# A change to a kernel

A Trainium2 kernel in raw Bass. Each change is traced through the code before it is run; then its result is given, and at the end why.

## The inputs

From the reference program:

~~~python
kernel_name = 'mk_conv_attn_hybrid_d2_conv_nchw512_r4_bd6749'
~~~

The reference program's inputs, by name, type and shape:

~~~text
x: float32 [8, 128, 56, 56]
L0_conv_qkv_w: float32 [384, 128]
L0_conv_rpb: float32 [16, 13, 13]
L0_conv_proj_w: float32 [128, 128]
L0_conv_proj_b: float32 [128]
L1_attn_Wq: float32 [128, 128]
L1_attn_bq: float32 [128]
L1_attn_Wk: float32 [128, 128]
L1_attn_bk: float32 [128]
L1_attn_Wv: float32 [128, 128]
L1_attn_bv: float32 [128]
L1_attn_Wo: float32 [128, 128]
L1_attn_bo: float32 [128]
L1_ffn_qidx: int32 [128, 128]
L1_ffn_scales: float32 [1024]
L1_ffn_W: float32 [128, 128]
~~~

## The kernel

This version passes the check below. Parts that the changes do not touch are left out, as marked.

~~~python
from contextlib import ExitStack
import numpy as np
import concourse.bass as bass
from concourse import mybir
F32 = mybir.dt.float32
BF16 = mybir.dt.bfloat16
I32 = mybir.dt.int32
ALU = mybir.AluOpType
ACT = mybir.ActivationFunctionType
AX = mybir.AxisListType
P = 128
SIDE = 56
TOK = SIDE * SIDE
BLK = 448
NBLK = TOK // BLK
KSZ = 7
NHEADS = 16
NDIM = P // NHEADS
QI, QJ = 2, 4
WI, WJ = QI + KSZ - 1, QJ + KSZ - 1
KEYS = WI * WJ
UNITS = SIDE // QJ
STRIPS = SIDE // QI
PADJ = KSZ // 2
WIDE = SIDE + 2 * PADJ
VROW = SIDE * 2
MASKED = -1.0e30
ROW_TYPES = [0, 1, 2, STRIPS - 2, STRIPS - 1]
S_BANK = [5, 5, 4]
KPAD = 96
PRIMED = 8
TURN_BANKS = [3, 4, 5, 7]
AHEADS = 8
ADIM = P // AHEADS
GH = 4
GROUPS = AHEADS // GH
CHUNKS = -(-TOK // P)
LAST = TOK - (CHUNKS - 1) * P
Q_PARTS = [0, 1, 2, 0, 1, 0]
K_PARTS = [0, 0, 0, 1, 1, 2]
ROWS = len(Q_PARTS) * ADIM
ROWSM = ROWS + 3
AUNITS = GROUPS * NBLK
QCH = 4
QN = BLK // QCH
MAXES = QCH * GH * NBLK
SPREAD_AT, INVERT_AT, PROJECT_AT, UPDATE_AT, TAIL_DONE = 0, 1, 3, 4, 5
MAX_CHUNKS = 23
def max_steps(c):
    at = (c - MAX_CHUNKS) % CHUNKS
    return range(-(-MAXES * at // CHUNKS), -(-MAXES * (at + 1) // CHUNKS))
FIRST_STEPS = max_steps(0).start
def max_banks(beside):
    last, steps = {}, []
    for m in range(MAXES):
        if not beside:
            bank = m % 6
        elif m < max_steps(TAIL_DONE).start:
            bank = [4, 5][m % 2]
        else:
            bank = [7, 4, 5][(m - max_steps(TAIL_DONE).start) % 3]
        steps.append((bank, last.get(bank)))
        last[bank] = m
    return steps, last
def max_step(m):
    return m // (GH * NBLK), m // NBLK % GH, m % NBLK
OWN = 7
NF4 = [-1.0, -0.6961928009986877, -0.5250730514526367, -0.39491748809814453, -0.28444138169288635,
       -0.18477343022823334, -0.09105003625154495, 0.0, 0.07958029955625534, 0.16093020141124725,
       0.24611230194568634, 0.33791524171829224, 0.44070982933044434, 0.5626170039176941,
       0.7229568362236023, 1.0]
NF4_BLOCK = 16
def shape_constants():
    c = np.zeros((P, 4 * P + GH + 3), np.float32)
    p = np.arange(P)
    c[:, 0:P] = np.eye(P)
    c[:, P:2 * P] = 1.0 / P
    c[:, 2 * P:3 * P] = (p[:, None] // 4 == p[None, :] // 4) / 4.0
    c[:, 3 * P:4 * P] = p[:, None] == 32 * (p[None, :] // 32) + ADIM
    c[:, 4 * P:4 * P + GH] = (p[:, None] % 32) // NDIM == np.arange(GH)[None, :]
    c[:, 4 * P + GH] = 1e-5
    c[:, 4 * P + GH + 1] = 1.0
    return c
def window_row(strip):
    return min(max(QI * strip - KSZ // 2, 0), SIDE - WI)
def first_key(i):
    return min(max(i - KSZ // 2, 0), SIDE - KSZ)
def hybrid_block(nc, images, x, consts, qkv_wT, rpb, proj_wT, proj_b, Wq, bq, Wk, bk, Wv, bv, Wo, bo,
                 qidx, scales, WT, out):
    vT_dram = nc.dram_tensor("vT_padded", (SIDE * WIDE, P), F32, kind="Internal").ap()
    with ExitStack() as ctx:
        def sb(name, shape, dt=F32):
            return ctx.enter_context(nc.sbuf_tensor(name, shape, dt))
        def sem(name):
            return ctx.enter_context(nc.semaphore(name))
        X = sb("X", [P, TOK])
        C = sb("C", [P, consts.shape[1]])
# ... lines 98 to 109 left out
        KP = sb("KP", [P, GROUPS, GH, TOK], BF16)
        stats = sb("stats", [P, NBLK, 6])
        gn = sb("gn", [P, 12])
# ... lines 113 to 119 left out
        arena = sb("arena", [P, 32192])
        def part(at, n, dt=F32):
            v = arena[:, at:at + n]
            return v if dt == F32 else v.bitcast(dt)
        QP = part(0, GROUPS * GH * TOK // 2, BF16).rearrange("p (g t) -> p g t", g=GROUPS)
        q_parts = part(12800, 4704, BF16).rearrange("p (n t) -> p n t", n=3)
        k_parts = part(17504, 4704, BF16).rearrange("p (n t) -> p n t", n=3)
        VA = part(22208, 6400).rearrange("p (c h e) -> p c h e", c=CHUNKS, h=AHEADS)
        PB = part(28608, 3584).rearrange("p (s h t) -> p s h t", s=2, h=GH)
        XN = part(28608, TOK)
        SD, SQ = part(0, TOK), part(12800, TOK)
        q_full, q_rest = part(3200, TOK), part(6400, TOK)
        k_full, k_rest = part(9600, TOK), part(0, TOK)
        Qn = part(0, TOK)
        Kn = part(3136, SIDE * WIDE)
        VTs = part(6608, 28 * P).rearrange("p (c e) -> p c e", c=28)
        QB = part(10192, 2 * UNITS * 32).rearrange("p (s u e) -> p s u e", s=2, u=UNITS)
        KS = part(11088, 2 * WI * WIDE).rearrange("p (s n) -> p s n", s=2)
        SC = part(12080, 2 * UNITS * KEYS).rearrange("p (s u k) -> p s u k", s=2, u=UNITS)
        PT = part(14320, 2 * UNITS * P).rearrange("p (s u e) -> p s u e", s=2, u=UNITS)
        VP = part(17904, 2 * UNITS * P).rearrange("p (s u e) -> p s u e", s=2, u=UNITS)
        SUMS = part(21488, 64).rearrange("p (a s n) -> p a s n", a=2, s=2)
        PVM = part(23280, BLK)
        NM = part(23728, 32).rearrange("p (s n) -> p s n", s=2)
        On = part(23760, TOK)
        W_up, codes = part(1000, P), part(1200, P, I32)
        PS = ctx.enter_context(nc.psum_tensor("PS", [P, 8, 512], F32))
        weights_in = sem("weights_in")
        paced = sem("paced")
        table_filled, table_rows_in, table_cols_in = sem("table_filled"), sem("table_rows_in"), sem("table_cols_in")
        vpad_out = sem("vpad_out")
        setup_dve, setup_pool, setup_pe = sem("setup_dve"), sem("setup_pool"), sem("setup_pe")
        x_in, y_out = sem("x_in"), sem("y_out")
        block_ready = sem("block_ready")
        freed_dve, freed_act = sem("freed_dve"), sem("freed_act")
        dve_chain = sem("dve_chain")
# ... lines 156 to 159 left out
        gn_sd = sem("gn_sd")
        gn_cols = sem("gn_cols")
        vT_out = sem("vT_out")
        keys_strip, queries_strip = sem("keys_strip"), sem("queries_strip")
        scores_in, biased, shifted, exps = sem("scores_in"), sem("biased"), sem("shifted"), sem("exps")
        turned, turned_read = sem("turned"), sem("turned_read")
        values_in = [sem("values_in0"), sem("values_in1")]
        summed, normalised = sem("summed"), sem("normalised")
        pv_in, out_strip = sem("pv_in"), sem("out_strip")
        q_split, k_split, k_chain = sem("q_split"), sem("k_split"), sem("k_chain")
        v_ones = sem("v_ones")
        parts_in = [sem("parts_in0"), sem("parts_in1")]
        max_scores, max_read = sem("max_scores"), sem("max_read")
        max_turned, shift_split, shift_in = sem("max_turned"), sem("shift_split"), sem("shift_in")
        sums_log, sums_inverse = sem("sums_log"), sem("sums_inverse")
        shift_negated = sem("shift_negated")
        row_max_in, shift_chain = sem("row_max_in"), sem("shift_chain")
        st_ready, exp_done, pv_done = sem("st_ready"), sem("exp_done"), sem("pv_done")
        attn_read, sums_spread, attn_normed, attn_proj, x_updated = (
            sem("attn_read"), sem("sums_spread"), sem("attn_normed"), sem("attn_proj"),
            sem("x_updated"))
        GN, NQ, NK, NV, PROJ, M2, V2, AQ, AK, AV, M3, V3, FFN = range(13)
# ... lines 182 to 185 left out
        READY = sum(count.values())
        count[GN] = 1
        freed_base = {s: sum(count[t] for t in range(s) if reader[t] == reader[s]) for s in reader}
        FREED = {e: sum(count[t] for t in reader if reader[t] == e) for e in ("dve", "act")}
        freed = {"dve": freed_dve, "act": freed_act}
        def wait_block(eng, b, stage, j):
            eng.wait_ge(block_ready, b * READY + (ready_base[stage] + j + 1))
        def wait_freed(eng, b, stage, j):
            eng.wait_ge(freed[reader[stage]], b * FREED[reader[stage]] + (freed_base[stage] + j + 1))
        def apart(eng):
            eng.sem_inc(paced, 1)
        def blk(t, j):
            return t[:, j * BLK:(j + 1) * BLK]
        def unit_index(b, unit):
            g, i, d = unit
            return b * AUNITS + (i + (g * NBLK + d))
        def columns(unit):
            g, i, d = unit
            start = i * BLK + d * BLK
            return slice(start, start + BLK) if isinstance(i, int) else bass.ds(start, BLK)
        def unit_queries(unit, h, at=0, n=BLK):
            g, i, d = unit
            start = i * (GH * BLK) + ((d * GH + h) * BLK + at)
            return slice(start, start + n) if isinstance(i, int) else bass.ds(start, n)
        def attention_units(eng, body):
            for g in range(GROUPS):
                def near(i, d):
                    k = g * NBLK + i + d
                    return (k // NBLK, k % NBLK, 0) if 0 <= k < AUNITS else None
                body({d: near(0, d) for d in (-1, 0, 1, 2)})
                with eng.Fori(1, NBLK - 2) as i:
                    body({d: (g, i, d) for d in (-1, 0, 1, 2)})
                for i in (NBLK - 2, NBLK - 1):
                    body({d: near(i, d) for d in (-1, 0, 1, 2)})
        LAST_UNIT = (GROUPS - 1, NBLK - 1, 0)
        block = ctx.enter_context(nc.Block())
        @block.sync
        def _(sp):
            for s in (biased, turned_read, out_strip, pv_in, exp_done, attn_read, x_updated, pv_done):
                sp.sem_inc(s, PRIMED)
            sp.sem_inc(shift_in, 16 * PRIMED)
            def load(dst, src):
                sp.dma_start(dst, src).then_inc(weights_in, 16)
            load(C[:, :], consts)
            load(W_qkv[:, :], qkv_wT)
            load(W_proj[:, :], proj_wT)
            load(W_q[:, :], Wq)
            load(W_k[:, :], Wk)
            load(W_v[:, :], Wv)
            load(W_up, WT)
# ... lines 236 to 269 left out
            sp.wait_ge(vpad_out, 32)
            sp.wait_ge(table_rows_in, 16 * len(ROW_TYPES) * QI * QJ)
            xv = x.rearrange("b c y x -> b c (y x)")
            yv = out.rearrange("b c y x -> b c (y x)")
            def load_values(row, k):
                for ky in range(WI):
                    src = bass.AP(tensor=vT_dram.tensor, offset=(row + ky) * (WIDE * P),
                                  ap=[[P, WJ], [QJ * P, UNITS], [1, P]])
                    sp.dma_start(VP[ky * WJ:(ky + 1) * WJ, k, :, :], src).then_inc(values_in[k], 16)
            with sp.Fori(0, images) as b:
                sp.dma_start(X[:, :], xv[bass.ds(b, 1)].rearrange("b c t -> (b c) t")).then_inc(x_in, 16)
                wait_freed(sp, b, NV, NBLK - 1)
                for r in range(2):
                    src = VTs[SIDE * r:SIDE * (r + 1), :, :]
                    dst = bass.AP(tensor=vT_dram.tensor, offset=(r * WIDE + PADJ) * P,
                                  ap=[[P, SIDE], [2 * WIDE * P, 28], [1, P]])
                    sp.dma_start(dst, src).then_inc(vT_out, 16)
                sp.wait_ge(vT_out, b * 32 + 32)
                sp.wait_ge(pads_zero, b * 3 + 3)
                load_values(window_row(0), 0)
                load_values(window_row(1), 1)
                with sp.Fori(1, STRIPS // 2 - 1) as t:
                    for k in range(2):
                        sp.wait_ge(pv_in, b * STRIPS + (t * 2 + (k - 1 + PRIMED)))
                        apart(sp)
                        load_values(t * 4 + (2 * k - 3), k)
                for k in range(2):
                    s = STRIPS - 2 + k
                    sp.wait_ge(pv_in, b * STRIPS + (s - 1 + PRIMED))
                    load_values(window_row(s), k)
                sp.wait_ge(q_split, b + 1)
                sp.wait_ge(k_split, b + 1)
                for g in range(GROUPS):
                    for h in range(GH):
                        c0 = (g * GH + h) * ADIM
                        for n in range(len(Q_PARTS)):
                            sp.dma_start(QP[n * ADIM:(n + 1) * ADIM, g, :].rearrange(
                                             "p (i h t) -> p i h t", h=GH, t=BLK)[:, :, h, :],
                                         q_parts[c0:c0 + ADIM, Q_PARTS[n], :]).then_inc(parts_in[g], 16)
                            sp.dma_start(KP[n * ADIM:(n + 1) * ADIM, g, h, :],
                                         k_parts[c0:c0 + ADIM, K_PARTS[n], :]).then_inc(parts_in[g], 16)
                def send_shift(g, i):
                    unit = (g, i, 0)
                    for n in range(3):
                        sp.wait_ge(shift_split, unit_index(b, unit) * 3 + (n + 1))
                        sp.dma_start(QP[ROWS + n:ROWS + n + 1, g, unit_queries(unit, 0, n=GH * BLK)]
                                     .rearrange("p (o t) -> p o t", t=QN), shift_parts[:, n, :]
                                     ).then_inc(shift_in, 16)
                for g in range(GROUPS):
                    with sp.Fori(0, NBLK) as i:
                        send_shift(g, i)
                for j in range(NBLK):
                    wait_freed(sp, b, FFN, j)
                    sp.dma_start(yv[bass.ds(b, 1)].rearrange("b c t -> (b c) t")[:, j * BLK:(j + 1) * BLK],
                                 blk(X, j)).then_inc(y_out, 16)
                sp.wait_ge(y_out, b * (16 * NBLK) + 16 * NBLK)
                apart(sp)
        @block.gpsimd
        def _(pool):
            pool.wait_ge(weights_in, 16 * 22)
            nc.gpsimd.memset(KP[96:128, :, :, :], 1.0).then_inc(setup_pool, 1)
            pool.wait_ge(setup_pool, 1)
            with pool.Fori(0, images) as b:
                nc.gpsimd.memset(Kn, 0.0).then_inc(pads_zero, 1)
                pool.wait_ge(pads_zero, b * 3 + 1)
                apart(pool)
                nc.gpsimd.memset(PT[64:96, :, :, :], 0.0).then_inc(pads_zero, 1)
                nc.gpsimd.memset(VP[64:96, :, :, :], 0.0).then_inc(pads_zero, 1)
                pool.wait_ge(pads_zero, b * 3 + 3)
                apart(pool)
                def spread_queries(tok0, k):
                    for i in range(QI):
                        src = Qn[:, bass.ds(tok0 + i * SIDE, SIDE)] if not isinstance(tok0, int) else \
                            Qn[:, tok0 + i * SIDE:tok0 + (i + 1) * SIDE]
                        dst = QB[:, k, :, :].rearrange("p u (h i j) -> p u h i j", h=GH, i=QI)[:, :, :, i, :]
                        src = src.rearrange("p (u o j) -> p u o j", o=1, j=QJ).to_broadcast([P, UNITS, GH, QJ])
                        m = head_mask.rearrange("p (o h a) -> p o h a", o=1, a=1).to_broadcast([P, UNITS, GH, QJ])
                        nc.gpsimd.tensor_tensor(dst, src, m, ALU.mult).then_inc(queries_strip, 1)
                def subtract_max(n, k):
                    pool.wait_ge(biased, (n + 1) * 6 + PRIMED)
                    m = NM[:, k, 0:UNITS].rearrange("p (u o) -> p u o", o=1).to_broadcast([P, UNITS, KEYS])
                    nc.gpsimd.tensor_tensor(SC[:, k, :, :], SC[:, k, :, :], m, ALU.add).then_inc(shifted, 1)
                def normalise(n, k):
                    pool.wait_ge(summed, n * 2 + 2)
                    r = SUMS[:, 1, k, 0:UNITS].rearrange("p (u o) -> p u o", o=1).to_broadcast([P, UNITS, KEYS])
                    nc.gpsimd.tensor_tensor(SC[:, k, :, :], SC[:, k, :, :], r, ALU.mult).then_inc(normalised, 1)
                wait_freed(pool, b, NQ, NBLK - 1)
                apart(pool)
                base = b * STRIPS
                def queries(s, k):
                    if not (isinstance(s, int) and s < 2):
                        pool.wait_ge(scores_in, base + (s - 1))
                    spread_queries(s * (QI * SIDE), k)
                queries(0, 0)
                queries(1, 1)
                with pool.Fori(0, STRIPS // 2 - 1) as t:
                    for k in range(2):
                        subtract_max(base + (t * 2 + k), k)
                        queries(t * 2 + (k + 2), k)
                        normalise(base + (t * 2 + k), k)
                for k in range(2):
                    subtract_max(base + (STRIPS - 2 + k), k)
                    normalise(base + (STRIPS - 2 + k), k)
                wait_freed(pool, b, AK, NBLK - 1)
                apart(pool)
                chain = [0]
                def own(ins):
                    ins.then_inc(k_chain, 1)
                    chain[0] += 1
                    pool.wait_ge(k_chain, b * 3 + chain[0])
                    apart(pool)
                own(nc.gpsimd.tensor_copy(k_parts[:, 0, :], k_full))
                own(nc.gpsimd.tensor_tensor(k_rest, k_full, k_parts[:, 0, :], ALU.subtract))
                own(nc.gpsimd.tensor_copy(k_parts[:, 1, :], k_rest))
                nc.gpsimd.tensor_tensor(k_parts[:, 2, :], k_rest, k_parts[:, 1, :],
                                        ALU.subtract).then_inc(k_split, 1)
                nc.gpsimd.memset(VA[:, 0:CHUNKS - 1, :, ADIM:32], 1.0).then_inc(v_ones, 1)
                nc.gpsimd.memset(VA[0:LAST, CHUNKS - 1, :, ADIM:32], 1.0).then_inc(v_ones, 1)
                pool.wait_ge(v_ones, b * 3 + 2)
                apart(pool)
                nc.gpsimd.memset(VA[LAST:P, CHUNKS - 1, :, :], 0.0).then_inc(v_ones, 1)
                pool.wait_ge(v_ones, b * 3 + 3)
                apart(pool)
                def split_shift(unit):
                    u = unit_index(b, unit)
                    pool.wait_ge(shift_negated, u + 1)
                    apart(pool)
                    nc.gpsimd.tensor_copy(shift_parts[:, 0, :], shift[:, 0, :]).then_inc(shift_split, 1)
                    pool.wait_ge(shift_split, u * 3 + 1)
                    nc.gpsimd.tensor_tensor(shift[:, 1, :], shift[:, 0, :], shift_parts[:, 0, :],
                                            ALU.subtract).then_inc(shift_chain, 1)
                    pool.wait_ge(shift_chain, u + 1)
                    apart(pool)
                    nc.gpsimd.tensor_copy(shift_parts[:, 1, :], shift[:, 1, :]).then_inc(shift_split, 1)
                    pool.wait_ge(shift_split, u * 3 + 2)
                    nc.gpsimd.tensor_tensor(shift_parts[:, 2, :], shift[:, 1, :], shift_parts[:, 1, :],
                                            ALU.subtract).then_inc(shift_split, 1)
                def normalise_unit(unit):
                    pool.wait_ge(sums_inverse, unit_index(b, unit) + 1)
                    nc.gpsimd.tensor_tensor(normed[:, :], tail[:, 0, :], tail[:, 1, :], ALU.mult).then_inc(attn_normed, 1)
                def attention_unit(units):
                    unit, after, before = units[0], units[1], units[-1]
                    if before is not None:
                        normalise_unit(before)
                    if after is not None:
                        split_shift(after)
# ... lines 416 to 420 left out
        def _(pe):
            mm = nc.tensor.matmul
            pe.wait_ge(setup_dve, len(NF4) + 2)
            pe.wait_ge(weights_in, 16 * 22)
            pe.wait_ge(setup_pool, 1)
            mm(PS[:, 0, 0:P], normed[:, 0:P], W_up, start=True, stop=True).then_inc(setup_pe, 1)
            pe.wait_ge(setup_dve, len(NF4) + 3)
            with pe.Fori(0, images) as b:
                for n in range(2):
                    pe.wait_ge(gn_cols, b * 3 + (n + 1))
                    mm(PS[:, 7, n:n + 1], group_w, gn[:, 3 * n:3 * n + 1], start=True,
                       stop=True).then_inc(block_ready, 1)
                pe.wait_ge(gn_cols, b * 3 + 3)
                for j in range(NBLK):
                    mm(PS[:, j, 0:BLK], W_qkv[:, 0:P], blk(XN, j), start=True, stop=True).then_inc(block_ready, 1)
                for j in range(NBLK):
                    wait_freed(pe, b, NQ, j)
                    mm(PS[:, j, 0:BLK], W_qkv[:, P:2 * P], blk(XN, j), start=True, stop=True).then_inc(block_ready, 1)
                for j in range(NBLK):
                    wait_freed(pe, b, NK, j)
# ... lines 441 to 463 left out
                def turn(n, k):
                    pe.wait_ge(normalised, n + 1)
                    for c in range(4):
                        pe.wait_ge(turned_read, n * 4 + (c - 3 + PRIMED))
                        for u in range(4 * c, min(4 * c + 4, UNITS)):
                            m = nc.tensor.transpose(PS[0:KEYS, TURN_BANKS[c], (u % 4) * P:(u % 4 + 1) * P],
                                                    SC[:, k, u, :], ident)
                        m.then_inc(turned, 1)
                def values(n, k, visit):
                    pe.wait_ge(turned_read, n * 4 + (4 + PRIMED))
                    pe.wait_ge(out_strip, n * 3 + PRIMED)
                    pe.wait_ge(values_in[k], visit)
                    for u in range(UNITS):
                        for g in range(4):
                            m = mm(PS[32 * g:32 * g + 32, 6, 32 * u:32 * u + 32],
                                   VP[0:KPAD, k, u, 32 * g:32 * g + 32], PT[0:KPAD, k, u, 32 * g:32 * g + 32],
                                   start=True, stop=True, tile_position=(0, 32 * g))
                    m.then_inc(pv_in, 1)
                VIS = 16 * WI
# ... lines 483 to 499 left out
                def layer_norm(mean_stage, var_stage, before, visit):
                    for j in range(NBLK):
                        wait_freed(pe, b, before, j) if before is not None else None
                        mm(PS[:, j, 0:BLK], mean_w, blk(X, j), start=True, stop=True).then_inc(block_ready, 1)
                    for j in range(NBLK):
                        wait_freed(pe, b, mean_stage, j)
                        pe.wait_ge(squared, b * (2 * NBLK) + (visit * NBLK + j + 1))
                        mm(PS[:, j, 0:BLK], mean_w, blk(SQ, j), start=True, stop=True).then_inc(block_ready, 1)
# ... lines 508 to 523 left out
                def score_for_max(unit, m, beside):
                    q, h, j = max_step(m)
                    u = unit_index(b, unit)
                    bank, read = max_banks(beside)[0][m]
                    if read is not None:
                        pe.wait_ge(max_read, u * MAXES + (read + 1))
                    elif beside and bank != 7:
                        second = isinstance(unit[1], int) and unit == (0, 1, 0)
                        last = max_banks(not second)[1][bank]
                        pe.wait_ge(max_read, u * MAXES + (last + 1 - MAXES))
                    mm(PS[0:QN, bank, 0:BLK], QP[0:ROWS, unit[0], unit_queries(unit, h, q * QN, QN)],
                       KP[0:ROWS, unit[0], h, j * BLK:(j + 1) * BLK], start=True, stop=True).then_inc(max_scores, 1)
                def turn_maxima(unit):
                    pe.wait_ge(row_max_in, unit_index(b, unit) + 1)
                    apart(pe)
                    nc.tensor.transpose(PS[0:GH * QCH, 7, 0:QN], row_max[0:QN, :],
                                        ident[0:QN, 0:QN]).then_inc(max_turned, 1)
                def spread(unit):
                    pe.wait_ge(attn_read, unit_index(b, unit) + (1 + PRIMED))
                    pe.wait_ge(x_updated, unit_index(b, unit) + PRIMED)
                    mm(PS[:, 7, 0:BLK], pick_sum, tail[:, 0, :], start=True, stop=True).then_inc(sums_spread, 1)
                def project(unit):
                    pe.wait_ge(attn_normed, unit_index(b, unit) + 1)
                    mm(PS[:, 7, 0:BLK], W_o[:, unit[0], :], normed[:, :], start=True,
                       stop=True).then_inc(attn_proj, 1)
# ... lines 549 to 552 left out
                    def weigh(c):
                        pe.wait_ge(exp_done, e * (2 * CHUNKS) + (2 * c + 2 + PRIMED))
                        if c == 0:
                            pe.wait_ge(attn_read, e + PRIMED)
                        for h in range(GH):
                            m = mm(PS[32 * h:32 * h + 32, 6, 0:BLK], VA[:, c, g * GH + h, :],
                                   PB[:, c % 2, h, :], start=(c == 0), stop=(c == CHUNKS - 1),
                                   tile_position=(0, 32 * h))
                        m.then_inc(pv_done, 1)
                    def scores_turned(c, p):
                        n = LAST if c == CHUNKS - 1 else P
                        pe.wait_ge(exp_done, e * (2 * CHUNKS) + (2 * c + p - 1 + PRIMED))
                        if n < P:
                            apart(pe)
                        for h in (2 * p, 2 * p + 1):
                            m = mm(PS[0:n, h, 0:BLK], KP[0:ROWSM, g, h, c * P:c * P + n],
                                   QP[0:ROWSM, g, unit_queries(unit, h)], start=True, stop=True)
                        m.then_inc(st_ready, 1)
# ... lines 571 to 578 left out
                        def maxima(n):
                            for m in steps[:n]:
                                score_for_max(later, m, True)
                            del steps[:n]
# ... lines 583 to 617 left out
        def _(act):
            act.wait_ge(weights_in, 16 * 22)
            with act.Fori(0, images) as b:
# ... lines 621 to 626 left out
                for j in range(NBLK):
                    wait_block(act, b, NV, j)
                    nc.scalar.activation(VTs[0:VROW, 4 * j:4 * j + 4, :].rearrange("p c e -> p (c e)"),
                                         PS[0:VROW, j, :], ACT.Copy).then_inc(freed_act, 1)
                base = b * STRIPS
                wait_freed(act, b, NK, NBLK - 1)
                act.wait_ge(pads_zero, b * 3 + 3)
                def keys(n, row, k, first):
                    if not first:
                        act.wait_ge(scores_in, n - 1)
                    src = Kn[:, bass.ds(row * WIDE, WI * WIDE)] if not isinstance(row, int) else \
                        Kn[:, row * WIDE:(row + WI) * WIDE]
                    nc.scalar.activation(KS[:, k, :], src, ACT.Copy).then_inc(keys_strip, 1)
                def exponentials(n, k):
                    act.wait_ge(shifted, n + 1)
                    v = SC[:, k, :, :].rearrange("p u k -> p (u k)")
                    nc.scalar.activation(v, v, ACT.Exp).then_inc(exps, 1)
                def read_turned(n, k):
                    for c in range(4):
                        act.wait_ge(turned, n * 4 + (c + 1))
                        if c == 0:
                            act.wait_ge(pv_in, n + (PRIMED - 1))
                        u0, u1 = 4 * c, min(4 * c + 4, UNITS)
                        nc.scalar.activation(PT[0:KEYS, k, u0:u1, :].rearrange("p u e -> p (u e)"),
                                             PS[0:KEYS, TURN_BANKS[c], 0:(u1 - u0) * P], ACT.Copy).then_inc(turned_read, 1)
                keys(base, window_row(0), 0, True)
                keys(base + 1, window_row(1), 1, True)
# ... lines 654 to 668 left out
                def layer_norm(mean_stage, var_stage):
                    for j in range(NBLK):
                        wait_freed(act, b, mean_stage, j)
                        nc.scalar.activation(blk(SQ, j), blk(XN, j), ACT.Square).then_inc(squared, 1)
                    for j in range(NBLK):
                        wait_block(act, b, var_stage, j)
                        nc.scalar.activation(blk(SD, j), PS[:, j, 0:BLK], ACT.Ln, bias=eps5).then_inc(freed_act, 1)
                    for j in range(NBLK):
                        if j == 0:
                            wait_freed(act, b, var_stage, NBLK - 1)
                        nc.scalar.activation(blk(SD, j), blk(SD, j), ACT.Exp, scale=-0.5).then_inc(rstd_in, 1)
                layer_norm(M2, V2)
                for stage, full, col in ((AQ, q_full, 1), (AK, k_full, 2)):
                    for j in range(NBLK):
                        wait_block(act, b, stage, j)
                        ins = nc.scalar.activation(blk(full, j), PS[:, j, 0:BLK], ACT.Identity,
                                                   bias=bias_cols[:, col:col + 1])
                        ins.then_inc(freed_act, 1)
                def negate_maxima(unit):
                    u = unit_index(b, unit)
                    act.wait_ge(max_turned, u + 1)
                    act.wait_ge(shift_in, u * (16 * 3) + 16 * PRIMED)
                    nc.scalar.activation(shift[:, 0, :], PS[0:GH * QCH, 7, 0:QN], ACT.Copy,
                                         scale=-1.0).then_inc(shift_negated, 1)
                def read_sums(unit):
                    u = unit_index(b, unit)
                    act.wait_ge(pv_done, u * CHUNKS + (CHUNKS + PRIMED))
                    act.wait_ge(x_updated, u + PRIMED)
                    nc.scalar.activation(tail[:, 0, :], PS[:, 6, 0:BLK], ACT.Copy).then_inc(attn_read, 1)
                def invert_sums(unit):
                    u = unit_index(b, unit)
                    act.wait_ge(sums_spread, u + 1)
                    nc.scalar.activation(tail[:, 1, :], PS[:, 7, 0:BLK], ACT.Ln).then_inc(sums_log, 1)
                    act.wait_ge(sums_log, u + 1)
                    nc.scalar.activation(tail[:, 1, :], tail[:, 1, :], ACT.Exp, scale=-1.0).then_inc(sums_inverse, 1)
                def attention_unit(units):
                    unit, after, before = units[0], units[1], units[-1]
                    e = unit_index(b, unit)
                    for c in range(CHUNKS):
# ... lines 708 to 712 left out
                        for p in range(2):
                            act.wait_ge(st_ready, e * (2 * CHUNKS) + (2 * c + p + 1))
                            if p == 0:
                                act.wait_ge(pv_done, e * CHUNKS + (c - 1 + PRIMED if c else PRIMED))
                            nc.scalar.activation(PB[0:n, c % 2, 2 * p:2 * p + 2, :], PS[0:n, 2 * p:2 * p + 2, 0:BLK],
                                                 ACT.Exp, scale=float(ADIM) ** -0.5).then_inc(exp_done, 1)
                    read_sums(unit)
                negate_maxima((0, 0, 0))
# ... lines 721 to 724 left out
        def _(dve):
            V = nc.vector
# ... lines 727 to 732 left out
            for k, value in enumerate(NF4):
                V.tensor_scalar(term, codes, float(k), value, ALU.is_equal, ALU.mult).then_inc(dve_chain, 1)
                dve.wait_ge(dve_chain, k + 1)
                if k == 0:
                    V.tensor_copy(w, term).then_inc(setup_dve, 1)
                else:
                    V.tensor_tensor(w, w, term, ALU.add).then_inc(setup_dve, 1)
                dve.wait_ge(setup_dve, k + 2)
            wv = w.rearrange("p (n e) -> p n e", e=NF4_BLOCK)
            s = scale_blocks[:, :].rearrange("p (n o) -> p n o", o=1).to_broadcast([P, P // NF4_BLOCK, NF4_BLOCK])
            V.tensor_tensor(wv, wv, s, ALU.mult).then_inc(setup_dve, 1)
            dve.wait_ge(setup_pe, 1)
            V.tensor_copy(W_ffn[:, :], PS[:, 0, 0:P]).then_inc(setup_dve, 1)
            dve.wait_ge(table_rows_in, 16 * len(ROW_TYPES) * QI * QJ)
            dve.wait_ge(vpad_out, 32)
            with dve.Fori(0, images) as b:
                chain = [0]
                def own(ins, alone=False):
                    ins.then_inc(dve_chain, 1)
                    chain[0] += 1
                    dve.wait_ge(dve_chain, b * OWN + (len(NF4) + chain[0]))
                    if alone:
                        apart(dve)
                dve.wait_ge(x_in, b * 16 + 16)
                for j in range(NBLK):
                    ins = V.bn_stats(stats[:, j, :], blk(X, j))
                own(ins, alone=True)
                V.bn_aggr(gn[:, 0:2], stats[:, :, :]).then_inc(gn_cols, 1)
                wait_block(dve, b, GN, 0)
                V.tensor_copy(gn[:, 4:5], PS[:, 7, 0:1]).then_inc(freed_dve, 1)
                wait_freed(dve, b, GN, 0)
                own(V.tensor_tensor(gn[:, 5:6], gn[:, 0:1], gn[:, 4:5], ALU.subtract))
                own(V.tensor_tensor(gn[:, 6:7], gn[:, 5:6], gn[:, 5:6], ALU.mult))
                V.tensor_tensor(gn[:, 3:4], gn[:, 6:7], gn[:, 1:2], ALU.add).then_inc(gn_cols, 1)
                dve.wait_ge(gn_sd, b + 1)
                own(V.reciprocal(gn[:, 8:9], gn[:, 7:8]))
                V.tensor_scalar(XN, X[:, :], gn[:, 4:5], gn[:, 8:9], ALU.subtract, ALU.mult).then_inc(gn_cols, 1)
                dve.wait_ge(pads_zero, b * 3 + 3)
                k_img = Kn.rearrange("p (y x) -> p y x", x=WIDE)
                rows = BLK // SIDE
                for j in range(NBLK):
                    wait_block(dve, b, NK, j)
                    V.tensor_copy(k_img[:, rows * j:rows * (j + 1), PADJ:PADJ + SIDE],
                                  PS[:, j, 0:BLK].rearrange("p (y x) -> p y x", x=SIDE)).then_inc(freed_dve, 1)
                base = b * STRIPS
                def add_bias(n, k, row_type, first):
# ... lines 779 to 781 left out
                    for bk_, u0, u1, kind in ((0, 0, 1, 0), (0, 1, 5, 1), (1, 5, 10, 1), (2, 10, 13, 1), (2, 13, 14, 2)):
                        at = (u0 - (0, 5, 10)[bk_]) * KEYS
                        m = u1 - u0
                        V.tensor_tensor(
                            SC[:, k, u0:u1, :], PS[:, bk_, at:at + m * KEYS].rearrange("p (u k) -> p u k", u=m),
                            nat_bias[:, row_type, kind:kind + 1, :].to_broadcast([P, m, KEYS]),
                            ALU.add).then_inc(biased, 1)
                    dve.wait_ge(biased, n * 6 + 5 + PRIMED)
                    V.tensor_reduce(NM[:, k, 0:UNITS], SC[:, k, :, :], AX.X, ALU.max, negate=True).then_inc(biased, 1)
                def sum_up(n, k):
                    dve.wait_ge(exps, n + 1)
                    V.tensor_reduce(SUMS[:, 0, k, 0:UNITS], SC[:, k, :, :], AX.X, ALU.add).then_inc(summed, 1)
                    dve.wait_ge(summed, n * 2 + 1)
                    V.reciprocal(SUMS[:, 1, k, 0:UNITS], SUMS[:, 0, k, 0:UNITS]).then_inc(summed, 1)
                def finish(n, k, tok0):
                    dve.wait_ge(pv_in, n + (1 + PRIMED))
                    V.tensor_tensor(PVM.rearrange("p (u h q) -> p u h q", u=UNITS, h=GH),
                                    PS[:, 6, 0:BLK].rearrange("p (u h q) -> p u h q", u=UNITS, h=GH),
                                    head_mask.rearrange("p (o h a) -> p o h a", o=1, a=1)
                                    .to_broadcast([P, UNITS, GH, QI * QJ]), ALU.mult).then_inc(out_strip, 1)
                    dve.wait_ge(out_strip, n * 3 + (1 + PRIMED))
                    v = PVM.rearrange("p (u h i j) -> p i u j h", u=UNITS, h=GH, i=QI)
                    for i in range(QI):
                        o = On[:, tok0 + i * SIDE:tok0 + (i + 1) * SIDE] if isinstance(tok0, int) else \
                            On[:, bass.ds(tok0 + i * SIDE, SIDE)]
                        V.tensor_reduce(o.rearrange("p (u j) -> p u j", u=UNITS), v[:, i], AX.X,
                                        ALU.add).then_inc(out_strip, 1)
                ROW = QI * SIDE
                add_bias(base, 0, 0, True)
# ... lines 811 to 815 left out
                        add_bias(base + (t * 2 + k), k, 2, False)
                        finish(base + (t * 2 + (k - 2)), k, t * (2 * ROW) + (k - 2) * ROW)
                        sum_up(base + (t * 2 + k), k)
                for s in (STRIPS - 2, STRIPS - 1):
                    add_bias(base + s, s % 2, s - (STRIPS - 5), False)
                    finish(base + (s - 2), s % 2, (s - 2) * ROW)
                    sum_up(base + s, s % 2)
                finish(base + (STRIPS - 2), 0, (STRIPS - 2) * ROW)
                finish(base + (STRIPS - 1), 1, (STRIPS - 1) * ROW)
                for j in range(NBLK):
                    wait_block(dve, b, PROJ, j)
                    V.scalar_tensor_tensor(out=blk(X, j), in0=PS[:, j, 0:BLK], scalar=bias_cols[:, 0:1],
                                           in1=blk(X, j), op0=ALU.add, op1=ALU.add).then_inc(freed_dve, 1)
                def layer_norm(mean_stage, var_stage, visit):
                    for j in range(NBLK):
                        wait_block(dve, b, mean_stage, j)
                        V.tensor_tensor(blk(XN, j), blk(X, j), PS[:, j, 0:BLK], ALU.subtract).then_inc(freed_dve, 1)
                    for j in range(NBLK):
                        dve.wait_ge(rstd_in, b * (2 * NBLK) + (visit * NBLK + j + 1))
                        V.tensor_tensor(blk(XN, j), blk(XN, j), blk(SD, j), ALU.mult).then_inc(normed_in, 1)
                layer_norm(M2, V2, 0)
                wait_freed(dve, b, AQ, NBLK - 1)
                own(V.tensor_copy(q_parts[:, 0, :], q_full))
                own(V.tensor_tensor(q_rest, q_full, q_parts[:, 0, :], ALU.subtract))
                own(V.tensor_copy(q_parts[:, 1, :], q_rest))
                V.tensor_tensor(q_parts[:, 2, :], q_rest, q_parts[:, 1, :], ALU.subtract).then_inc(q_split, 1)
                for j in range(NBLK):
                    wait_block(dve, b, AV, j)
                    m = min(4, CHUNKS - 4 * j)
                    n = LAST if m == 1 else P
                    V.tensor_tensor(VA[0:n, 4 * j:4 * j + m, :, 0:ADIM],
                                    PS[0:n, j, 0:m * P].rearrange("p (c h e) -> p c h e", c=m, h=AHEADS),
                                    bv_rows[0:n, :].rearrange("p (o h e) -> p o h e", o=1, h=AHEADS)
                                    .to_broadcast([n, m, AHEADS, ADIM]), ALU.add).then_inc(freed_dve, 1)
                def take_max(unit, m, beside):
                    q, h, j = max_step(m)
                    dve.wait_ge(max_scores, unit_index(b, unit) * MAXES + (m + 1))
                    V.tensor_reduce(block_max[0:QN, h * QCH + q, j:j + 1], PS[0:QN, max_banks(beside)[0][m][0], 0:BLK],
                                    AX.X, ALU.max).then_inc(max_read, 1)
                def row_maxima(unit):
                    dve.wait_ge(max_read, (unit_index(b, unit) + 1) * MAXES)
                    V.tensor_reduce(row_max[0:QN, :], block_max[0:QN, :, :], AX.X, ALU.max).then_inc(row_max_in, 1)
                    dve.wait_ge(row_max_in, unit_index(b, unit) + 1)
                def update_x(unit):
                    dve.wait_ge(attn_proj, unit_index(b, unit) + 1)
                    xb = X[:, columns(unit)]
                    if unit[0] == 0:
                        ins = V.scalar_tensor_tensor(out=xb, in0=PS[:, 7, 0:BLK], scalar=bias_cols[:, 3:4],
                                                     in1=xb, op0=ALU.add, op1=ALU.add)
                    else:
                        ins = V.tensor_tensor(xb, xb, PS[:, 7, 0:BLK], ALU.add)
                    ins.then_inc(x_updated, 1)
                def attention_unit(units):
                    unit, after, before = units[0], units[1], units[-1]
                    for c in range(CHUNKS):
                        if before is not None and c == UPDATE_AT:
                            update_x(before)
                        if c == MAX_CHUNKS and after is not None:
                            row_maxima(after)
                        later = units[1 if c < MAX_CHUNKS else 2]
                        for m in max_steps(c) if later is not None else ():
                            take_max(later, m, True)
# ... lines 878 to 883 left out
                update_x(LAST_UNIT)
                dve.wait_ge(x_updated, b * AUNITS + (AUNITS + PRIMED))
                layer_norm(M3, V3, 1)
                for j in range(NBLK):
                    wait_block(dve, b, FFN, j)
                    V.tensor_tensor(blk(X, j), blk(X, j), PS[:, j, 0:BLK], ALU.add).then_inc(freed_dve, 1)
                assert chain[0] == OWN, chain
def kernel(x, L0_conv_qkv_w, L0_conv_rpb, L0_conv_proj_w, L0_conv_proj_b, L1_attn_Wq, L1_attn_bq, L1_attn_Wk,
# ... lines 892 to 902 left out
    for name, a in args.items():
        a = np.ascontiguousarray(a)
        arrays[f"in_{name}"] = a
        aps[name] = nc.dram_tensor(f"in_{name}", a.shape, mybir.dt.from_np(a.dtype), kind="ExternalInput").ap()
    aps["out"] = nc.dram_tensor("out_y", arrays["in_x"].shape, F32, kind="ExternalOutput").ap()
# ... lines 908 to 911 left out
~~~

## The check

Each version is built for the chip and then run in the instruction-level simulator with its race detector on. The run must end, and the outputs must be finite and agree with the reference within bounds. A version can fail by a data race, a semaphore race, a deadlock, NaN or inf, wrong values, a read of memory that it has not written, or a refusal by the build. The simulator fills memory that was never written with NaN and refuses most reads of bytes that still belong to an earlier tile. The race detector takes semaphore waits and drains, with what follows from them, as order. Queue order serves between TensorE's matmuls and transposes, except in the row-tile case below; on another engine it does not order a compute instruction's write after an earlier compute instruction's read, whatever the distance. It also counts as data races, when nothing orders them, two engines on one PSUM bank and 32-partition quadrant, reads included; two matmuls from different row tiles of one tiling mode into one bank and quadrant; and two Pool instructions in which different Q7 cores both read or both write the same 16 partitions, the cores being counted from each operand's start partition. A wait on an engine's compute instruction covers its earlier compute instructions. Most reads of SBUF or PSUM bytes last written under another tensor's name are refused, padding included.

## Change 1, to the kernel above

~~~diff
--- before.py
+++ after.py
@@ -64,7 +64,7 @@
     return steps, last
 def max_step(m):
     return m // (GH * NBLK), m // NBLK % GH, m % NBLK
-OWN = 7
+OWN = 5
 NF4 = [-1.0, -0.6961928009986877, -0.5250730514526367, -0.39491748809814453, -0.28444138169288635,
        -0.18477343022823334, -0.09105003625154495, 0.0, 0.07958029955625534, 0.16093020141124725,
        0.24611230194568634, 0.33791524171829224, 0.44070982933044434, 0.5626170039176941,
@@ -127,7 +127,8 @@
         VA = part(22208, 6400).rearrange("p (c h e) -> p c h e", c=CHUNKS, h=AHEADS)
         PB = part(28608, 3584).rearrange("p (s h t) -> p s h t", s=2, h=GH)
         XN = part(28608, TOK)
-        SD, SQ = part(0, TOK), part(12800, TOK)
+        XF = part(12800, TOK)
+        SD, SQ = part(0, TOK), part(3200, TOK)
         q_full, q_rest = part(3200, TOK), part(6400, TOK)
         k_full, k_rest = part(9600, TOK), part(0, TOK)
         Qn = part(0, TOK)
@@ -135,13 +136,13 @@
         VTs = part(6608, 28 * P).rearrange("p (c e) -> p c e", c=28)
         QB = part(10192, 2 * UNITS * 32).rearrange("p (s u e) -> p s u e", s=2, u=UNITS)
         KS = part(11088, 2 * WI * WIDE).rearrange("p (s n) -> p s n", s=2)
-        SC = part(12080, 2 * UNITS * KEYS).rearrange("p (s u k) -> p s u k", s=2, u=UNITS)
-        PT = part(14320, 2 * UNITS * P).rearrange("p (s u e) -> p s u e", s=2, u=UNITS)
-        VP = part(17904, 2 * UNITS * P).rearrange("p (s u e) -> p s u e", s=2, u=UNITS)
-        SUMS = part(21488, 64).rearrange("p (a s n) -> p a s n", a=2, s=2)
-        PVM = part(23280, BLK)
-        NM = part(23728, 32).rearrange("p (s n) -> p s n", s=2)
-        On = part(23760, TOK)
+        SC = part(15936, 2 * UNITS * KEYS).rearrange("p (s u k) -> p s u k", s=2, u=UNITS)
+        PT = part(18176, 2 * UNITS * P).rearrange("p (s u e) -> p s u e", s=2, u=UNITS)
+        VP = part(21760, 2 * UNITS * P).rearrange("p (s u e) -> p s u e", s=2, u=UNITS)
+        On = part(25344, TOK)
+        SUMS = part(12080, 64).rearrange("p (a s n) -> p a s n", a=2, s=2)
+        NM = part(12144, 32).rearrange("p (s n) -> p s n", s=2)
+        PVM = part(12176, BLK)
         W_up, codes = part(1000, P), part(1200, P, I32)
         PS = ctx.enter_context(nc.psum_tensor("PS", [P, 8, 512], F32))
         weights_in = sem("weights_in")
@@ -166,7 +167,7 @@
         values_in = [sem("values_in0"), sem("values_in1")]
         summed, normalised = sem("summed"), sem("normalised")
         pv_in, out_strip = sem("pv_in"), sem("out_strip")
-        q_split, k_split, k_chain = sem("q_split"), sem("k_split"), sem("k_chain")
+        q_split, k_split, k_rest_in = sem("q_split"), sem("k_split"), sem("k_rest_in")
         v_ones = sem("v_ones")
         parts_in = [sem("parts_in0"), sem("parts_in1")]
         max_scores, max_read = sem("max_scores"), sem("max_read")
@@ -223,7 +224,8 @@
         def _(sp):
             for s in (biased, turned_read, out_strip, pv_in, exp_done, attn_read, x_updated, pv_done):
                 sp.sem_inc(s, PRIMED)
-            sp.sem_inc(shift_in, 16 * PRIMED)
+            for s in (shift_in, y_out):
+                sp.sem_inc(s, 16 * PRIMED)
             def load(dst, src):
                 sp.dma_start(dst, src).then_inc(weights_in, 16)
             load(C[:, :], consts)
@@ -276,8 +278,8 @@
                     src = bass.AP(tensor=vT_dram.tensor, offset=(row + ky) * (WIDE * P),
                                   ap=[[P, WJ], [QJ * P, UNITS], [1, P]])
                     sp.dma_start(VP[ky * WJ:(ky + 1) * WJ, k, :, :], src).then_inc(values_in[k], 16)
+            sp.dma_start(XF, xv[0]).then_inc(x_in, 16)
             with sp.Fori(0, images) as b:
-                sp.dma_start(X[:, :], xv[bass.ds(b, 1)].rearrange("b c t -> (b c) t")).then_inc(x_in, 16)
                 wait_freed(sp, b, NV, NBLK - 1)
                 for r in range(2):
                     src = VTs[SIDE * r:SIDE * (r + 1), :, :]
@@ -297,17 +299,28 @@
                     s = STRIPS - 2 + k
                     sp.wait_ge(pv_in, b * STRIPS + (s - 1 + PRIMED))
                     load_values(window_row(s), k)
-                sp.wait_ge(q_split, b + 1)
-                sp.wait_ge(k_split, b + 1)
                 for g in range(GROUPS):
-                    for h in range(GH):
-                        c0 = (g * GH + h) * ADIM
-                        for n in range(len(Q_PARTS)):
-                            sp.dma_start(QP[n * ADIM:(n + 1) * ADIM, g, :].rearrange(
-                                             "p (i h t) -> p i h t", h=GH, t=BLK)[:, :, h, :],
-                                         q_parts[c0:c0 + ADIM, Q_PARTS[n], :]).then_inc(parts_in[g], 16)
-                            sp.dma_start(KP[n * ADIM:(n + 1) * ADIM, g, h, :],
-                                         k_parts[c0:c0 + ADIM, K_PARTS[n], :]).then_inc(parts_in[g], 16)
+                    for part_q in range(3):
+                        sp.wait_ge(q_split, b * 3 + (part_q + 1))
+                        for h in range(GH):
+                            c0 = (g * GH + h) * ADIM
+                            for n in (n for n, m in enumerate(Q_PARTS) if m == part_q):
+                                sp.dma_start(QP[n * ADIM:(n + 1) * ADIM, g, :].rearrange(
+                                                 "p (i h t) -> p i h t", h=GH, t=BLK)[:, :, h, :],
+                                             q_parts[c0:c0 + ADIM, part_q, :]).then_inc(parts_in[g], 16)
+                    for part_k in range(3):
+                        sp.wait_ge(k_split, b * 3 + (part_k + 1))
+                        for h in range(GH):
+                            c0 = (g * GH + h) * ADIM
+                            rows = [n for n, m in enumerate(K_PARTS) if m == part_k]
+                            n0, n = rows[0], len(rows)
+                            for n in rows:
+                                sp.dma_start(KP[n * ADIM:(n + 1) * ADIM, g, h, :],
+                                             k_parts[c0:c0 + ADIM, part_k, :]).then_inc(parts_in[g], 16)
+                for g in range(GROUPS):
+                    sp.wait_ge(parts_in[g], (b + 1) * (16 * 2 * GH * len(Q_PARTS)))
+                apart(sp)
+                sp.dma_start(XF, xv[bass.ds((b + 1) % images, 1)].rearrange("b c t -> (b c) t")).then_inc(x_in, 16)
                 def send_shift(g, i):
                     unit = (g, i, 0)
                     for n in range(3):
@@ -322,8 +335,8 @@
                     wait_freed(sp, b, FFN, j)
                     sp.dma_start(yv[bass.ds(b, 1)].rearrange("b c t -> (b c) t")[:, j * BLK:(j + 1) * BLK],
                                  blk(X, j)).then_inc(y_out, 16)
-                sp.wait_ge(y_out, b * (16 * NBLK) + 16 * NBLK)
-                apart(sp)
+            sp.wait_ge(y_out, images * (16 * NBLK) + 16 * PRIMED)
+            sp.wait_ge(x_in, (images + 1) * 16)
         @block.gpsimd
         def _(pool):
             pool.wait_ge(weights_in, 16 * 22)
@@ -372,17 +385,6 @@
                     normalise(base + (STRIPS - 2 + k), k)
                 wait_freed(pool, b, AK, NBLK - 1)
                 apart(pool)
-                chain = [0]
-                def own(ins):
-                    ins.then_inc(k_chain, 1)
-                    chain[0] += 1
-                    pool.wait_ge(k_chain, b * 3 + chain[0])
-                    apart(pool)
-                own(nc.gpsimd.tensor_copy(k_parts[:, 0, :], k_full))
-                own(nc.gpsimd.tensor_tensor(k_rest, k_full, k_parts[:, 0, :], ALU.subtract))
-                own(nc.gpsimd.tensor_copy(k_parts[:, 1, :], k_rest))
-                nc.gpsimd.tensor_tensor(k_parts[:, 2, :], k_rest, k_parts[:, 1, :],
-                                        ALU.subtract).then_inc(k_split, 1)
                 nc.gpsimd.memset(VA[:, 0:CHUNKS - 1, :, ADIM:32], 1.0).then_inc(v_ones, 1)
                 nc.gpsimd.memset(VA[0:LAST, CHUNKS - 1, :, ADIM:32], 1.0).then_inc(v_ones, 1)
                 pool.wait_ge(v_ones, b * 3 + 2)
@@ -684,6 +686,10 @@
                         ins = nc.scalar.activation(blk(full, j), PS[:, j, 0:BLK], ACT.Identity,
                                                    bias=bias_cols[:, col:col + 1])
                         ins.then_inc(freed_act, 1)
+                wait_freed(act, b, AK, NBLK - 1)
+                nc.scalar.activation(k_parts[:, 0, :], k_full, ACT.Copy).then_inc(k_split, 1)
+                act.wait_ge(k_rest_in, b + 1)
+                nc.scalar.activation(k_parts[:, 1, :], k_rest, ACT.Copy).then_inc(k_split, 1)
                 def negate_maxima(unit):
                     u = unit_index(b, unit)
                     act.wait_ge(max_turned, u + 1)
@@ -755,7 +761,7 @@
                         apart(dve)
                 dve.wait_ge(x_in, b * 16 + 16)
                 for j in range(NBLK):
-                    ins = V.bn_stats(stats[:, j, :], blk(X, j))
+                    ins = V.bn_stats(stats[:, j, :], blk(XF, j))
                 own(ins, alone=True)
                 V.bn_aggr(gn[:, 0:2], stats[:, :, :]).then_inc(gn_cols, 1)
                 wait_block(dve, b, GN, 0)
@@ -766,7 +772,7 @@
                 V.tensor_tensor(gn[:, 3:4], gn[:, 6:7], gn[:, 1:2], ALU.add).then_inc(gn_cols, 1)
                 dve.wait_ge(gn_sd, b + 1)
                 own(V.reciprocal(gn[:, 8:9], gn[:, 7:8]))
-                V.tensor_scalar(XN, X[:, :], gn[:, 4:5], gn[:, 8:9], ALU.subtract, ALU.mult).then_inc(gn_cols, 1)
+                V.tensor_scalar(XN, XF, gn[:, 4:5], gn[:, 8:9], ALU.subtract, ALU.mult).then_inc(gn_cols, 1)
                 dve.wait_ge(pads_zero, b * 3 + 3)
                 k_img = Kn.rearrange("p (y x) -> p y x", x=WIDE)
                 rows = BLK // SIDE
@@ -822,10 +828,11 @@
                     sum_up(base + s, s % 2)
                 finish(base + (STRIPS - 2), 0, (STRIPS - 2) * ROW)
                 finish(base + (STRIPS - 1), 1, (STRIPS - 1) * ROW)
+                dve.wait_ge(y_out, b * (16 * NBLK) + 16 * PRIMED)
                 for j in range(NBLK):
                     wait_block(dve, b, PROJ, j)
                     V.scalar_tensor_tensor(out=blk(X, j), in0=PS[:, j, 0:BLK], scalar=bias_cols[:, 0:1],
-                                           in1=blk(X, j), op0=ALU.add, op1=ALU.add).then_inc(freed_dve, 1)
+                                           in1=blk(XF, j), op0=ALU.add, op1=ALU.add).then_inc(freed_dve, 1)
                 def layer_norm(mean_stage, var_stage, visit):
                     for j in range(NBLK):
                         wait_block(dve, b, mean_stage, j)
@@ -835,10 +842,17 @@
                         V.tensor_tensor(blk(XN, j), blk(XN, j), blk(SD, j), ALU.mult).then_inc(normed_in, 1)
                 layer_norm(M2, V2, 0)
                 wait_freed(dve, b, AQ, NBLK - 1)
-                own(V.tensor_copy(q_parts[:, 0, :], q_full))
+                def split_step(ins, n):
+                    ins.then_inc(q_split, 1)
+                    dve.wait_ge(q_split, b * 3 + n)
+                split_step(V.tensor_copy(q_parts[:, 0, :], q_full), 1)
                 own(V.tensor_tensor(q_rest, q_full, q_parts[:, 0, :], ALU.subtract))
-                own(V.tensor_copy(q_parts[:, 1, :], q_rest))
+                split_step(V.tensor_copy(q_parts[:, 1, :], q_rest), 2)
                 V.tensor_tensor(q_parts[:, 2, :], q_rest, q_parts[:, 1, :], ALU.subtract).then_inc(q_split, 1)
+                dve.wait_ge(k_split, b * 3 + 1)
+                V.tensor_tensor(k_rest, k_full, k_parts[:, 0, :], ALU.subtract).then_inc(k_rest_in, 1)
+                dve.wait_ge(k_split, b * 3 + 2)
+                V.tensor_tensor(k_parts[:, 2, :], k_rest, k_parts[:, 1, :], ALU.subtract).then_inc(k_split, 1)
                 for j in range(NBLK):
                     wait_block(dve, b, AV, j)
                     m = min(4, CHUNKS - 4 * j)
~~~

### Trace

1. The diff, hunk by hunk:
 - `OWN` goes from 7 to 5, which changes the `dve_chain` stride per image.
 - New `XF = part(12800, TOK)`, and `SQ` moves from 12800 to 3200.
 - SC, PT, VP, On, SUMS, NM and PVM move within `arena`.
 - Semaphore `k_chain` goes and `k_rest_in` comes.
 - `y_out` is primed with 16*8.
 - The image load goes to XF: once before the loop, then once per image, counted on `x_in`.
 - The q/k part DMAs are issued part by part, each behind `q_split` or `k_split` at three steps per image, followed by waits on `parts_in`.
 - The `y_out` wait leaves the sync loop. Two waits follow the loop.
 - Pool's split of k goes. ScalarE does parts 0 and 1, VectorE does `k_rest` and part 2.
 - GroupNorm reads XF. PROJ adds XF and writes X after a `y_out` wait. `split_step` counts on `q_split`.

2. `OWN`. The `own` calls per image are bn_stats, gn 5:6, gn 6:7, the reciprocal and q_rest, which makes 5. `assert chain[0] == OWN` holds, and the waits b*5 + 16 + n follow.

3. Arena map in fp32 columns:
 - Conv stage: Qn 0..3136, Kn 3136..6608, VTs 6608..10192, QB ..11088, KS ..12080, SUMS 12080..12144, NM ..12176, PVM 12176..12624, XF 12800..15936, SC 15936..18176, PT ..21760, VP ..25344, On 25344..28480, XN 28608..31744. All are disjoint.
 - Attention stage: QP 0..12544 (8*3136/2), q_parts 12800..17504, k_parts 17504..22208, VA 22208..28608.
 - Between them: k_rest 0..3136, q_full 3200..6336, q_rest 6400..9536, k_full 9600..12736.

4. Does SQ at 3200 collide in the first layer norm? It lies over Kn. Kn's last readers are the `keys` activations, and their strips pass through scores, PROJ and M2 before ScalarE's `wait_freed(act, b, mean_stage, j)`. q_full is then written only after `wait_block(act, b, AQ, j)`, by which time PE has finished V2's reads of SQ. This closes.

5. In the second layer norm, could Pool's `memset(Kn, 0.0)` of the next image meet SQ? Pool's end of iteration (lines 416 to 420) is left out. In the passing code SQ at 12800..15936 overlapped PT at 14320, whose rows 64:96 Pool also clears at the start of an image. No printed wait on another engine stands between the Kn and PT memsets, so whatever orders one orders the other. No fault is shown here.

6. XF. The first load gives `x_in` 16, matching b=0's wait of 16. The load issued in image 0 gives 32, matching b=1. The total is (images+1)*16, as the final wait says. VectorE reads XF in PROJ and only later writes q_parts over it. The reload waits for both `parts_in` at (b+1)*768. Each group has 6 q and 6 k DMAs for each of 4 heads, so 48*16 = 768. The part reads are complete before XF is overwritten.

7. X and `y_out`. The VectorE wait is b*112 + 128 against a prime of 128. At b=0 it is met by the prime, and at b=1 by all seven stores. The rewrite of X is ordered after the stores.

8. `k_split`. ScalarE gives 3b+1. VectorE waits for it, writes k_rest and raises `k_rest_in`. ScalarE then gives 3b+2, and VectorE gives 3b+3. The increments are ordered by waits and there is no cycle.

9. The early part DMAs. Sync now does `sp.wait_ge(q_split, b * 3 + (part_q + 1))`. For b=0, g=0, part_q=0 that is 1, raised by `split_step(V.tensor_copy(q_parts[:, 0, :], q_full), 1)`. Sync then issues the DMA into `QP[n * ADIM:(n + 1) * ADIM, g, :]` for n = 0, 1, 3, i.e. partitions 0..32 and 48..64. Is the destination free at that moment?

10. QP group 0 covers fp32 columns 0..6272. For h=0 and i=4 the block starts at bf16 column 4*1792 = 7168, i.e. fp32 3584..3808. That lies inside q_full 3200..6336. After `q_split` 1, VectorE's next instruction is `V.tensor_tensor(q_rest, q_full, q_parts[:, 0, :], ALU.subtract)`, which reads q_full on all partitions and columns.

11. Does anything order that read before the DMA write? Sync's earlier waits are `pv_in`, `values_in`'s issues and `q_split` ≥ 1. The subtract counts on `dve_chain`, which sync does not wait on. The old code waited for `q_split` b+1 and `k_split` b+1 before any such DMA, and those waits are gone. The two accesses are therefore unordered.

12. More of the same kind follows. `V.tensor_tensor(k_rest, k_full, ...)` writes columns 0..3136, while QP group 0 part 0 (and later parts 1 and 2) is being put there. Its data can overwrite query rows already delivered. The sync wait for `k_split` comes only after the group's q DMAs. Group 1 covers 6272..12544, over q_rest and k_full, but sync reaches it after group 0's `k_split` wait of 3, which closes that group.

13. Other operands: ScalarE copies fp32 SBUF into bf16 SBUF, and the PVM, NM and SUMS readers finish before k_full is written, through On and PROJ. `(b + 1) % images` in `bass.ds` rests on the builder's expressions, and nothing printed refuses it.

14. Ranking. The group 0 overlap happens in the first image on every schedule, since no wait relates the DMA write to the q_full read. Wrong values from k_rest over QP would also follow, but the race detector would report first. No deadlock precedes it. The forecast is a data race between the QP part DMA and VectorE's accesses to q_full and k_rest.

Verdict before the run: it fails with a data race (chance of passing: 4 in 100).

### Result

The version failed with a data race.

~~~text
RaceCondition: Single-core race (core 0)
READ(arena) without proper synchronization with prior op WRITE(arena) that updates parts_in0 to 16, but this READ only waited on parts_in0 >= 0. The prior op is SDMA packets on HWDGE queue of SP (qSPDynamicHW) engines 0,1,2,3,4,5,6,7,8,9,10,11,12,13,14,15 (#315 on engine 0).
Prior Instruction I-320 :  SP DMACopy wait:S[q_split]>=R[SP_tmp_317] out=[dt.bfloat16@arena_set:[[64384, 16], [1792, 7], [1, 448]]] in=[dt.bfloat16@arena_set+25600:[[64384, 16], [448, 7], [1, 448]]] queue=qSPDynamicHW mode=Copy oob_is_err=True cce_op=AluOpType.bypass single_packet=False ant_dge_precooked=False  update:S[parts_in0]+=16
Current Instruction I-12661 : DVE TensorTensor wait:S[q_split]>=R[DVE_tmp_12658] out=[dt.float32@arena_set+6400:[[32192, 128], [1, 3136]]] in=[dt.float32@arena_set+3200:[[32192, 128], [1, 3136]], dt.bfloat16@arena_set+25600:[[64384, 128], [1, 3136]]] op=AluOpType.subtract  update:S[dve_chain]++1
~~~

## Trying a fix

Steps 9 to 12 find this: I-320, released by `q_split`, writes QP while I-12661 reads `q_full` and counts on `dve_chain`. QP also covers `q_rest`, `k_full`, `k_rest`, so its DMAs need `k_split` 3b+3. Running the KP loop first supplies that and keeps KP's early DMAs.

~~~diff
--- before.py
+++ after.py
@@ -301,12 +301,4 @@
                     load_values(window_row(s), k)
                 for g in range(GROUPS):
-                    for part_q in range(3):
-                        sp.wait_ge(q_split, b * 3 + (part_q + 1))
-                        for h in range(GH):
-                            c0 = (g * GH + h) * ADIM
-                            for n in (n for n, m in enumerate(Q_PARTS) if m == part_q):
-                                sp.dma_start(QP[n * ADIM:(n + 1) * ADIM, g, :].rearrange(
-                                                 "p (i h t) -> p i h t", h=GH, t=BLK)[:, :, h, :],
-                                             q_parts[c0:c0 + ADIM, part_q, :]).then_inc(parts_in[g], 16)
                     for part_k in range(3):
                         sp.wait_ge(k_split, b * 3 + (part_k + 1))
@@ -318,4 +310,12 @@
                                 sp.dma_start(KP[n * ADIM:(n + 1) * ADIM, g, h, :],
                                              k_parts[c0:c0 + ADIM, part_k, :]).then_inc(parts_in[g], 16)
+                    for part_q in range(3):
+                        sp.wait_ge(q_split, b * 3 + (part_q + 1))
+                        for h in range(GH):
+                            c0 = (g * GH + h) * ADIM
+                            for n in (n for n, m in enumerate(Q_PARTS) if m == part_q):
+                                sp.dma_start(QP[n * ADIM:(n + 1) * ADIM, g, :].rearrange(
+                                                 "p (i h t) -> p i h t", h=GH, t=BLK)[:, :, h, :],
+                                             q_parts[c0:c0 + ADIM, part_q, :]).then_inc(parts_in[g], 16)
                 for g in range(GROUPS):
                     sp.wait_ge(parts_in[g], (b + 1) * (16 * 2 * GH * len(Q_PARTS)))
~~~

The third `k_split` count comes from VectorE's last split instruction, after both ScalarE copies and every split of q, so no reader or writer of the four buffers remains when QP is written. KP lies outside `arena`. Each group still counts 768 on `parts_in`, and no wait forms a cycle. The remaining risk is a second fault hidden behind the first, likely in the left-out end of Pool's image or in the early load of `XF`. Chance of passing: 82 in 100.

The patched version passed the check.

The run confirms the reordering in the simulator's check; the patched version was not run on a chip. It cures the fault: when the loop over `part_q` is reached, `k_split` has reached 3b+3. It gives up the overlap of the query DMAs with the splits, so their `q_split` waits are already met there, while group 0's DMAs into `KP` still start part by part (group 1's come after group 0's last `k_split` wait, as in change 1). "QP also covers" is true of `k_full` only up to column 12544 of 12736.

## Why change 1 failed

The check's rule decides it: semaphore waits, with what follows from them, make order, and no wait joined the DMA's write to VectorE's read. The passing kernel has the same overlap of QP and the split buffers, but there `sp.wait_ge(q_split, b + 1)` and `sp.wait_ge(k_split, b + 1)` preceded every part DMA.

A chip could be harmed: the DMA engines run independently of VectorE, so `q_full` can be overwritten before it is read, and `k_rest` at 0..3136 can overwrite delivered queries. Not run.

The trace in hindsight. The forecast was right. Steps 9 to 11 decided it. Step 9 is false in "for n = 0, 1, 3, i.e. partitions 0..32 and 48..64": `Q_PARTS` holds 0 at n = 0, 3, 5, so the partitions are 0..16, 48..64 and 80..96; the overlap stands. Step 11's list of sync's earlier waits is also inexact: it omits the waits on NV's freed count, `vT_out` and `pads_zero`, and sync only issues `values_in`'s DMAs without waiting on them; none of these orders the subtract. Step 12's second fault, `k_rest` over QP group 0, was not reported by the failing run; in the patched version the buffers still overlap, but the query DMAs come after `k_split` 3b+3. Step 5 rested on left-out lines and step 13 left the `bass.ds` modulo open; the patched version's pass settles both for the simulator.

To carry over. When one wait for a whole stage is split so that DMAs start after its first part, compare each DMA's destination columns with every buffer the later parts still read or write. The old wait may also have guarded overlapping scratch.
